# A change to a kernel

A Trainium2 kernel in raw Bass. Each change is traced through the code before it is run; then its result is given, and at the end why.

## The inputs

From the reference program:

~~~python
kernel_name = 'mk_vit_tower_d1_tok_img1024_r4_ebd50e'
~~~

The reference program's inputs, by name, type and shape:

~~~text
x: float32 [64, 3, 256, 256]
L0_tok_scharr: float32 [2, 1, 3, 3]
L0_attn_w: float32 [256]
L0_attn_u: float32 [256]
L0_attn_time_mix_k: float32 [1, 1, 256]
L0_attn_time_mix_v: float32 [1, 1, 256]
L0_attn_time_mix_r: float32 [1, 1, 256]
L0_attn_Wk: float32 [256, 256]
L0_attn_Wv: float32 [256, 256]
L0_attn_Wr: float32 [256, 256]
L0_attn_Wo: float32 [256, 256]
L0_ffn_Wg: float32 [8, 256]
L0_ffn_ln_scale: float32 [8, 256]
L0_ffn_ln_bias: float32 [8, 256]
L0_ffn_W1: float32 [8, 256, 64]
L0_ffn_b1: float32 [8, 64]
L0_ffn_W2: float32 [8, 64, 256]
L0_ffn_b2: float32 [8, 256]
~~~

## The kernel

This version passes the check below. Parts that the changes do not touch are left out, as marked.

~~~python
import concourse.bass as bass
from concourse import mybir
from contextlib import ExitStack
F32 = mybir.dt.float32
F32R = mybir.dt.float32r
BF16 = mybir.dt.bfloat16
ALU = mybir.AluOpType
ACT = mybir.ActivationFunctionType
AXIS_X = mybir.AxisListType.X
GRAY_WEIGHTS = (0.2989, 0.587, 0.114)
LN_EPS = 1e-5
# ... lines 12 to 23 stand in the diff
    def filling(self):
        return isinstance(self.j, int) and UNROLL * self.j + self.u < FFN
    def first(self):
        return isinstance(self.j, int) and UNROLL * self.j + self.u == 0
    def has(self, stage):
        return not isinstance(self.j, int) or 0 <= UNROLL * self.j + self.u - stage < self.pairs
    def buf(self, stage, n=2):
        return (self.u - stage) % n
    def count(self, stage, per_pair, k, back=0):
        v = self.j * (UNROLL * per_pair) + (per_pair * (self.u - stage - back) + k)
        return min(max(0, v), per_pair * self.pairs) if isinstance(v, int) else v
    def dma_count(self, stage, dmas, n=2, back=0):
        v = self.j * (UNROLL // n * 16 * dmas) + 16 * dmas * ((self.u - stage - back) // n + 1)
        return max(0, v) if isinstance(v, int) else v
    def results(self, k, back=0):
        return RESULTS_AHEAD + self.count(FFN, 2, k, back)
def vision_layer(nc, x, scharr, w, u, time_mix_k, time_mix_v, time_mix_r, Wk, Wv, Wr, Wo,
                 Wg, ln_scale, ln_bias, W1, b1, W2, b2, out):
    B, NCOL, T, D = x.shape
    E, _, H = W1.shape
    P = 128
    PAIRS = B // 2
    HALF = T // P
    CH = D // P
    NB = HALF * 2
    NM = E * H // P
    assert T == 256 and D == 256 and NCOL == 3 and E == 8 and E * H == 512
    assert PAIRS % UNROLL == 0 and PAIRS // UNROLL >= 2
# ... lines 52 to 69 stand in the diff
        step_diff = normed
        mixed_hi, mixed_lo = [[sb(f"mixed_{n}_{part}", [P, NB, T], F32R) for n in "kvr"] for part in ("hi", "lo")]
        gap = sb("gap", [P, NB, T])
        v_sb = sb("v_sb", [P, NB, T])
# ... lines 74 to 86 left out
        normed2 = sb("normed2", [P, NB, D])
        normed2_hi = sb("normed2_hi", [P, CH, 2, T], F32R)
        normed2_lo = sb("normed2_lo", [P, CH, 2, T], F32R)
# ... lines 90 to 98 left out
        best = sb("best", [P, NB])
        rank = sb("rank", [P, NB, E])
# ... lines 101 to 109 stand in the diff
        w1_hi, w1_lo = [sb(f"w1_{n}", [P, CH, E * H], F32R) for n in ("hi", "lo")]
        b1_full = sb("b1_full", [P, NM])
        w2_sb = sb("w2_sb", [P, NM, D])
        b2_parts = sb("b2_parts", [P, D], BF16)
        mask_rows = sb("mask_rows", [P, E * H], BF16)
        exp_w = sb("exp_w", [P, CH])
        neg_exp_w = sb("neg_exp_w", [P, CH])
        cap_less_u = sb("cap_less_u", [P, CH])
# ... lines 118 to 127 stand in the diff
        b2_raw = edge[3][:, 2, :]
# ... lines 129 to 141 stand in the diff
        BANK_EDGE, BANK_WO, BANK_K, BANK_V, BANK_R = (0, 1, 2, 3), (4, 5), (6, 7), (0, 1), (7, 0)
        BANK_W = (5, 6, 7, 4)
# ... lines 144 to 159 stand in the diff
        s_normed, s_normed_ps, s_normed_t = sem("normed"), sem("normed_ps"), sem("normed_t")
        s_diff, s_mixed, s_proj_ps = sem("diff"), sem("mixed"), sem("proj_ps")
        s_mixed_hi, s_mixed_lo = sem("mixed_hi_done"), sem("mixed_lo_done")
        s_rwkv_hi, s_rwkv_lo = sem("rwkv_hi_done"), sem("rwkv_lo_done")
        s_v, s_gate = sem("v"), sem("gate")
        s_max, s_gap, s_fresh_arg, s_decay_arg, s_cap_arg, s_exps = [sem(n) for n in (
            "max_done", "gap_done", "fresh_arg", "decay_arg", "cap_arg", "exps")]
        s_den_state, s_den, s_fresh_v, s_num_state = [sem(n) for n in (
            "den_state_done", "den_done", "fresh_v_done", "num_state_done")]
        s_log_den, s_recip, s_bonus_v, s_num, s_gated, s_rwkv = [sem(n) for n in (
# ... lines 170 to 173 left out
        s_shift = sem("shift")
        s_normed_i = (s_normed, s_normed2)
        s_logits_sum = sem("logits_sum")
        s_logits, s_best, s_hits, s_ranked, s_best_rank, s_route, s_route_ps, s_route_t = [sem(n) for n in (
            "logits", "best_done", "hits", "ranked", "best_rank_done", "route", "route_ps", "route_t")]
        s_hidden_ps, s_hidden, s_y_ps, s_result = [sem(n) for n in (
            "hidden_ps", "hidden_done", "y_ps", "result_done")]
        def run_steps(eng, step, setup_before={}):
            for i in range(UNROLL):
# ... lines 183 to 194 stand in the diff
        def _(sp):
            def load_planes(j, c, buf):
                for half in range(HALF):
                    first = j * (UNROLL * 6) + 6 * c
# ... lines 199 to 211 stand in the diff
                     for r, t in zip(ROW_TM, (time_mix_k, time_mix_v, time_mix_r))]
            rows += [(ROW_SCALE, ln_scale.rearrange("e (r c) -> (e r) c", c=P)),
                     (ROW_BIAS, ln_bias.rearrange("e (r c) -> (e r) c", c=P)),
                     (ROW_B1, b1.rearrange("e h -> (e h)").rearrange("(r c) -> r c", c=P))]
# ... lines 216 to 222 stand in the diff
                for ct in range(CH):
                    sp.dma_start(w1_raw[:, ct, :].rearrange("p (e h) -> p e h", e=E),
                                 W1[:, ct * P:(ct + 1) * P, :].rearrange("e p h -> p e h")).then_inc(s_w1_in, 16)
                for i in range(3):
                    sp.dma_start(b2_raw[32 * i:32 * i + E, :], b2).then_inc(s_b2_in, 16)
                sp.dma_start(w_raw[3], Wo.rearrange("(a p) c -> p a c", p=P)).then_inc(s_wo_in, 16)
# ... lines 229 to 256 stand in the diff
                        sp.wait_ge(s_result, at.results(half + 1))
# ... lines 258 to 288 stand in the diff
                pool.memset(t[:, :, 0:1], 0.0)
            for e in range(E):
                pool.memset(descending[:, e:e + 1], float(E - e))
# ... lines 292 to 298 stand in the diff
        def _(dve):
            own = [0]
            def done(ins):
# ... lines 302 to 351 stand in the diff
            def setup_projections():
# ... lines 353 to 359 stand in the diff
                    split_weights(i, 1.0)
                assert own[0] == SETUP_PROJECTIONS
            def setup_first():
# ... lines 363 to 369 left out
            def setup_output_projection():
# ... lines 371 to 375 left out
                for m in range(NM):
                    for i in range(2):
                        rows = slice(64 * i, 64 * i + 64)
                        col = m * E + 2 * m + i
                        ins = dve.tensor_tensor(b1_full[rows, m:m + 1], b1_ps[rows, col:col + 1],
# ... lines 381 to 410 left out
            def residual(half, at):
                dve.wait_ge(s_wo_ps, at.count(PROJ, 2, half + 1))
# ... lines 413 to 432 stand in the diff
                                      AXIS_X, ALU.add).then_inc(s_logits_sum, 1)
                if at.has(EDGE):
                    edge_sum(0, at)
                if at.has(WKV):
                    dve.wait_ge(s_gated, at.count(WKV, 1, 1, back=1))
# ... lines 438 to 440 left out
                if at.has(WKV):
                    dve.wait_ge(s_gap, at.count(WKV, 2, 2, back=1))
# ... lines 443 to 457 left out
                if at.has(FFN):
# ... lines 459 to 475 left out
                    dve.tensor_tensor(groups[:, :, 3, 0:E], rank[:, :, :],
                                      best_rank[:, :].unsqueeze(2).to_broadcast([P, NB, E]),
                                      ALU.not_equal).then_inc(s_route, 1)
                if at.has(PROJ):
                    dve.wait_ge(s_result, at.results(2, back=1))
                    residual(0, at)
                    residual(1, at)
                if at.has(PROJ):
                    dve.wait_ge(s_resid, at.count(PROJ, 2, 2))
                    layer_norm_moments(1, resid[at.buf(PROJ)])
# ... lines 486 to 504 stand in the diff
                    dve.scalar_tensor_tensor(out=neg_shift[:, :], in0=moments[0][:, :, 0], scalar=-1.0,
                                             in1=rstd[0][:, :], op0=ALU.mult, op1=ALU.mult).then_inc(s_shift, 1)
                if at.has(PROJ):
                    dve.wait_ge(s_rstd[1], at.count(PROJ, 1, 1))
                    dve.wait_ge(s_normed2_ps, at.count(PROJ, 2, 2, back=1))
                    for b in range(NB):
# ... lines 511 to 518 stand in the diff
                                           ALU.mult, ALU.add).then_inc(s_den_state, 1)
                    dve.wait_ge(s_v, at.count(WKV, 2, 2))
                    dve.wait_ge(s_den_state, at.count(WKV, 1, 1))
                    dve.tensor_tensor(fresh[:, :, 1:T + 1], fresh[:, :, 1:T + 1], v_sb[:, :, :],
                                      ALU.mult).then_inc(s_fresh_v, 1)
                    dve.wait_ge(s_exps, at.count(WKV, 3, 3))
                    dve.tensor_tensor(den[:, :, :], bonus[:, :, :], den_state[:, :, 0:T],
# ... lines 526 to 533 stand in the diff
                                           ALU.mult, ALU.add).then_inc(s_num_state, 1)
                    dve.wait_ge(s_num_state, at.count(WKV, 1, 1))
# ... lines 536 to 538 left out
                if at.has(PROJ):
                    dve.wait_ge(s_hidden_ps, at.count(FFN, 4, 4))
                    for ct in range(CH):
                        dve.wait_ge(s_normed2_hi, at.count(PROJ, 2, ct + 1))
# ... lines 543 to 545 left out
                if at.has(WKV):
                    dve.wait_ge(s_num, at.count(WKV, 1, 1))
# ... lines 548 to 555 stand in the diff
                        dve.wait_ge(s_y_ps, at.count(FFN, 2, half + 1))
                        dve.tensor_tensor(edge[at.buf(FFN, 4)][:, 2 * half:2 * half + 2, :],
                                          pair_view(bank[BANK_Y[half]]), resid[at.buf(FFN)][:, 2 * half:2 * half + 2, :],
                                          ALU.add).then_inc(s_result, 1)
                if at.has(WKV):
                    dve.wait_ge(s_gated, at.count(WKV, 1, 1))
                    dve.wait_ge(s_recip, at.count(WKV, 1, 1))
                    dve.tensor_tensor(rwkv, bonus[:, :, :], den[:, :, :], ALU.mult).then_inc(s_rwkv, 1)
# ... lines 564 to 580 left out
            def mix(i, at):
                for ct in range(CH):
                    seg = slice(2 * ct, 2 * ct + 2)
                    ins = dve.scalar_tensor_tensor(
# ... lines 585 to 588 left out
            def mixed_rest(i, stage, at):
                dve.wait_ge(s_mixed_hi, at.count(stage, 3, i + 1))
                dve.wait_ge(s_proj_ps, at.count(stage, 6, 2 * i + 2, back=1))
                dve.tensor_tensor(mixed_lo[i][:, :, :], mixed[i], mixed_hi[i][:, :, :].bitcast(F32), ALU.subtract
                                  ).then_inc(s_mixed_lo, 1)
            def flat(t):
# ... lines 595 to 605 stand in the diff
                act.wait_ge(s_moments[i], at.count(stage, 1, 1))
                act.activation(log_var[i][:, :], moments[i][:, :, 1], ACT.Ln, bias=eps[:, i:i + 1],
                               scale=1.0 if i == 0 else 1.0 + LN_EPS).then_inc(s_log_var[i], 1)
                act.wait_ge(s_log_var[i], at.count(stage, 1, 1))
                act.activation(rstd[i][:, :], log_var[i][:, :], ACT.Exp, scale=-0.5).then_inc(s_rstd[i], 1)
# ... lines 611 to 617 stand in the diff
                    act.activation(dst, bank[BANK_EDGE[2 * half + c]][:, :], ACT.Abs).then_inc(s_abs, 1)
# ... lines 619 to 631 stand in the diff
                if at.u == 0:
                    act.preload_act_table_set("natural_log_exp_and_others")
                if at.has(WKV):
                    act.wait_ge(s_mixed_lo, at.count(WKV, 3, 2))
                    copy_v(0, at)
                    act.wait_ge(s_num_state, at.count(WKV, 1, 1, back=1))
# ... lines 638 to 671 left out
                if at.has(EDGE) and (at.has(PROJ) or not at.filling()):
                    reciprocal_std(0, EDGE, at)
                if at.has(PROJ):
# ... lines 675 to 682 stand in the diff
                        act.activation(hidden[:, m, :, :], pair_view(bank[BANK_HIDDEN[m]]), ACT.Gelu,
# ... lines 684 to 687 left out
                if at.has(PROJ):
                    act.wait_ge(s_hidden_ps, at.count(FFN, 4, 4))
                    for ct in range(CH):
                        act.wait_ge(s_normed2_ps, at.count(PROJ, 2, ct + 1))
                        act.activation(normed2_hi[:, ct, :, :], pair_view(bank[BANK_NORMED2[ct]]), ACT.Copy
                                       ).then_inc(s_normed2_hi, 1)
                if at.has(WKV):
# ... lines 695 to 702 stand in the diff
                    act.activation(den[:, :, :], den[:, :, :], ACT.Ln).then_inc(s_log_den, 1)
                    act.wait_ge(s_log_den, at.count(WKV, 1, 1))
                    act.activation(den[:, :, :], den[:, :, :], ACT.Exp, scale=-1.0).then_inc(s_recip, 1)
                if at.has(EDGE):
                    act.wait_ge(s_mixed, at.count(EDGE, 3, 3, back=1))
                    for ct in range(CH):
                        act.wait_ge(s_normed_ps, at.count(EDGE, 2, ct + 1))
                        act.activation(normed_t[:, 2 * ct:2 * ct + 2, 1:T + 1], pair_view(bank[BANK_NORMED[ct]]),
                                       ACT.Copy).then_inc(s_normed_t, 1)
                if at.has(WKV):
                    act.wait_ge(s_wo_ps, at.count(PROJ, 2, 2))
                    act.wait_ge(s_rwkv, at.count(WKV, 1, 1))
                    act.activation(rwkv_hi[:, :, :], rwkv, ACT.Copy).then_inc(s_rwkv_hi, 1)
# ... lines 716 to 718 left out
            def normalise(at):
                act.wait_ge(s_normed_ps, at.count(EDGE, 2, 2, back=1))
                act.wait_ge(s_mixed, at.count(EDGE, 3, 3, back=1))
                act.wait_ge(s_shift, at.count(EDGE, 1, 1))
                for b in range(NB):
# ... lines 724 to 733 stand in the diff
                act.activation(mixed_hi[i][:, :, :], mixed[i], ACT.Copy).then_inc(s_mixed_hi, 1)
# ... lines 735 to 738 left out
            def copy_v(ct, at):
                act.wait_ge(s_proj_ps, at.count(WKV, 6, 3 + ct))
                act.activation(v_sb[:, 2 * ct:2 * ct + 2, :], pair_view(bank[BANK_V[ct]]), ACT.Copy
                               ).then_inc(s_v, 1)
# ... lines 743 to 749 stand in the diff
                for ct in range(CH):
                    for dt in range(CH):
# ... lines 752 to 758 stand in the diff
            for i in range(3):
                ins = transposed_weights(i)
            ins.then_inc(s_pe_setup, 1)
            pe.wait_ge(s_dve_setup, SETUP_CONV)
            def before_projections():
                pe.wait_ge(s_dve_setup, SETUP_PROJECTIONS)
# ... lines 765 to 776 left out
            def before_experts():
                pe.wait_ge(s_w2_in, 16)
                pe.wait_ge(s_cleared, CLEARED_MASK)
            def project(at, i, ct, dst):
                for kt in range(CH):
                    for n, (weights, part) in enumerate(((w_hi, mixed_hi), (w_lo, mixed_hi), (w_hi, mixed_lo))):
                        ins = pe.matmul(dst[:, :], weights[i][:, kt, ct * P:(ct + 1) * P],
                                        part[i][:, 2 * kt:2 * kt + 2, :].rearrange("p i t -> p (i t)"),
                                        start=(kt == 0 and n == 0), stop=(kt == CH - 1 and n == 2))
# ... lines 786 to 793 stand in the diff
                            pe.wait_ge(s_gate, at.count(WKV, 2, 2, back=1))
                        elif n < 3:
# ... lines 796 to 810 stand in the diff
                    project(at, 0, 0, bank[BANK_K[0]])
                    pe.wait_ge(s_gate, at.count(WKV, 2, 1, back=1))
                    if at.has(FFN):
                        pe.wait_ge(s_logits_sum, at.count(FFN, 1, 1))
                    project(at, 0, 1, bank[BANK_K[1]])
                    pe.wait_ge(s_mixed_lo, at.count(WKV, 3, 2))
                    for ct in range(CH):
                        pe.wait_ge(s_abs, at.count(EDGE, 4, ct + 1))
# ... lines 819 to 825 left out
                if at.has(FFN):
                    pe.wait_ge(s_normed2_lo, at.count(FFN, 2, 2))
                    for m in range(NM):
                        ps = bank[BANK_HIDDEN[m]]
# ... lines 830 to 832 left out
                        elif m < 3:
                            pe.wait_ge(s_resid, at.count(PROJ, 2, m))
                        else:
                            pe.wait_ge(s_gap, at.count(WKV, 2, 1))
                        for kt in range(CH):
                            for n, (weights, part) in enumerate(((w1_hi, normed2_hi), (w1_lo, normed2_hi),
                                                                 (w1_hi, normed2_lo))):
                                pe.matmul(ps[:, :], weights[:, kt, m * P:(m + 1) * P],
                                          part[:, kt, :, :].rearrange("p i t -> p (i t)"),
# ... lines 842 to 848 stand in the diff
                                    ins = pe.transpose(route_ps[:, col:col + P], route[:, 2 * half + i, :], ident_bf[:, :])
                            ins.then_inc(s_route_ps, 1)
                        if m == 1:
                            pe.wait_ge(s_route_t, at.count(FFN, 1, 1))
# ... lines 853 to 872 left out
                if at.has(FFN):
                    pe.wait_ge(s_hidden, at.count(FFN, 4, 4))
                    for half in range(HALF):
                        for i in range(2):
                            ps = bank[BANK_Y[half]][:, i * D:(i + 1) * D]
                            rows = slice(half * P, (half + 1) * P)
# ... lines 879 to 889 left out
                if at.has(PROJ):
                    pe.wait_ge(s_normed2_lo, at.count(PROJ, 2, 2))
                    pe.wait_ge(s_gate, at.count(WKV, 2, 1))
                    for half in range(HALF):
                        for i in range(2):
                            rows = slice(half * P, (half + 1) * P)
# ... lines 896 to 901 left out
            def transposed(src, n, ct):
                for i in range(2):
                    for half in range(HALF):
                        col = i * T + half * P
# ... lines 906 to 908 left out
            def output_projection(half, at):
                for i in range(2):
                    for kt in range(CH):
                        for n, (part, weights) in enumerate(((rwkv_hi, w_hi), (rwkv_hi, w_lo), (rwkv_lo, w_hi))):
                            ins = pe.matmul(bank[BANK_WO[half]][:, i * D:(i + 1) * D],
# ... lines 914 to 921 stand in the diff
_OUTS = [((64, 256, 256), 'float32')]
# ... lines 923 to 940 left out
~~~

## The check

Each version is built for the chip and then run in the instruction-level simulator with its race detector on. The run must end, and the outputs must be finite and agree with the reference within bounds. A version can fail by a data race, a semaphore race, a deadlock, NaN or inf, wrong values, a read of memory that it has not written, or a refusal by the build. The simulator fills memory that was never written with NaN and refuses most reads of bytes that still belong to an earlier tile. The race detector takes semaphore waits and drains, with what follows from them, as order. Queue order serves between TensorE's matmuls and transposes, except in the row-tile case below; on another engine it does not order a compute instruction's write after an earlier compute instruction's read, whatever the distance. It also counts as data races, when nothing orders them, two engines on one PSUM bank and 32-partition quadrant, reads included; two matmuls from different row tiles of one tiling mode into one bank and quadrant; and two Pool instructions in which different Q7 cores both read or both write the same 16 partitions, the cores being counted from each operand's start partition. A wait on an engine's compute instruction covers its earlier compute instructions. Most reads of SBUF or PSUM bytes last written under another tensor's name are refused, padding included.

## Change 1, to the kernel above

~~~diff
--- before.py
+++ after.py
@@ -12,12 +12,12 @@
 NEVER = -1e38
 BONUS_CAP = 40.0
 MASK_OUT = -float(2 ** 40)
-GRAY, EDGE, WKV, PROJ, FFN = range(5)
+LOAD, GRAY, EDGE, WKV, PROJ, FFN = range(6)
 RESULTS_AHEAD = 2
 UNROLL = 4
-SETUP_HALO_GRAY, SETUP_HALO, SETUP_IDENT, SETUP_PARAMS = 3, 4, 6, 14
-SETUP_CONV, SETUP_PROJECTIONS, SETUP_EXPERTS, SETUP_ALL = 14, 21, 32, 36
-CLEARED_B2, CLEARED_SHIFT, CLEARED_BUILT_SHIFT, CLEARED_MASK = 1, 2, 5, 8
+SETUP_PARAMS, SETUP_CONV = 7, 7
+SETUP_PROJECTIONS, SETUP_EXPERTS, SETUP_ALL = 14, 25, 29
+CLEARED_B2, CLEARED_IDENT, CLEARED_TAPS, CLEARED_MASK = 1, 3, 7, 10
 class Step:
     def __init__(self, j, u, pairs):
         self.j, self.u, self.pairs = j, u, pairs
@@ -52,18 +52,23 @@
     ROW_W, ROW_U, ROW_TM = 0, 2, (4, 6, 8)
     ROW_SCALE, ROW_BIAS, ROW_B1 = 10, 10 + E * CH, 10 + 2 * E * CH
     ROWS = ROW_B1 + NM
+    ROW_TILE = 32
+    TILES = T // ROW_TILE
+    PITCH = D + 2
+    IMAGE = (T + 2) * PITCH
+    TAPS = 3 * ROW_TILE + 6
+    X_DMAS = 10
     x_planes = x.rearrange("n c h w -> (n c) h w")
-    gray_halo_dram = nc.dram_tensor("gray_halo_dram", [2, P, D + 2], F32).ap()
+    gray_dram = nc.dram_tensor("gray_dram", [2, 2, T + 2, PITCH], F32).ap()
     with ExitStack() as ctx:
         def sb(name, shape, dt=F32):
             return ctx.enter_context(nc.sbuf_tensor(name, shape, dt))
         def sem(name):
             return ctx.enter_context(nc.semaphore(name))
         planes = [sb(f"planes{i}", [P, NB, NCOL, D]) for i in range(2)]
-        gray = sb("gray", [P, NB, D])
-        gray_hi = sb("gray_hi", [P, NB, D + 2], F32R)
-        gray_lo = sb("gray_lo", [P, NB, D + 2], F32R)
-        halo = sb("halo", [P, 2, 2, D], F32R)
+        gray = sb("gray", [P, NB, PITCH])
+        rows_in = sb("rows_in", [P, TILES, 2, D])
+        zero_row = sb("zero_row", [4, PITCH])
         edge = [sb(f"edge{i}", [P, NB, D]) for i in range(4)]
         normed = sb("normed", [P, NB, D])
         normed_t = sb("normed_t", [P, NB, T + 1])
@@ -101,9 +106,8 @@
         best_rank = sb("best_rank", [P, NB])
         ident = sb("ident", [P, P])
         ident_bf = sb("ident_bf", [P, P], BF16)
-        band_hi = sb("band_hi", [P, 6, P], F32R)
-        band_lo = sb("band_lo", [P, 6, P], F32R)
-        band_halo = sb("band_halo", [P, 2 * HALF, P], F32R)
+        taps = sb("taps", [P, 3, ROW_TILE])
+        conv_w = sb("conv_w", [P, 2, ROW_TILE])
         params = sb("params", [P, ROWS])
         w_hi, w_lo = [[sb(f"w_{n}_{p}", [P, CH, D], F32R) for n in "kvro"] for p in ("hi", "lo")]
         wg_parts = sb("wg_parts", [P, CH, 2 * E], F32R)
@@ -118,10 +122,7 @@
         cap = sb("cap", [P, 1])
         eps = sb("eps", [P, 2])
         descending = sb("descending", [P, E])
-        scharr_all = sb("scharr_all", [P, 18])
         scharr_dj = sb("scharr_dj", [P, 6])
-        scharr_hi = sb("scharr_hi", [P, 6], F32R)
-        scharr_lo = sb("scharr_lo", [P, 6], F32R)
         w_raw = [(gate, bonus)[i // 2][:, 2 * (i % 2):2 * (i % 2) + 2, :] for i in range(4)]
         wg_raw = edge[3][0:E, 0, :]
         params_raw = edge[3][0:ROWS, 1, 0:P]
@@ -129,13 +130,7 @@
         b2_rest = edge[3][:, 3, :]
         b2_mid = den_state[:, 0, 0:128].bitcast(BF16)
         w1_raw = hidden[:, 0:2, :, :].rearrange("p a b c -> p a (b c)")
-        halo_planes = v_sb[:, 0:3, :]
-        halo_gray = v_sb[:, 3, :]
-        halo_hi, halo_lo = [t[:, 0, :, :].rearrange("p i t -> p (i t)")[:, 0:D + 2]
-                            for t in (normed2_hi, normed2_lo)]
         w1_scaled = resid[0][:, :, :].rearrange("p (a b) d -> p a (b d)", a=CH)
-        shift = normed2[:, 0:3, 0:P]
-        band = normed[:, 0:3, :].rearrange("p a (b m) -> p (a b) m", b=2)
         bank = [ctx.enter_context(nc.psum_tensor(f"bank{i}", [P, 512], F32)) for i in range(8)]
         logits_parts = bank[7][:, 0:NB * 2 * E].rearrange("p (b e) -> p b e", b=NB)
         route_ps = bank[2][:, 0:256].bitcast(BF16)
@@ -144,16 +139,16 @@
         BANK_HIDDEN, BANK_NORMED2, BANK_Y, BANK_NORMED = (3, 4, 5, 6), (1, 2), (3, 4), (5, 6)
         params_ps, wg_ps, b1_ps = bank[0][:, 0:ROWS], bank[5][:, 0:CH * E], bank[5][:, 64:64 + NM * E]
         planes_in = [sem(f"planes_in{i}") for i in range(2)]
-        s_params_in, s_scharr_in, s_scharr_dj_in = sem("params_in"), sem("scharr_in"), sem("scharr_dj_in")
+        s_params_in, s_scharr_dj_in, s_borders = sem("params_in"), sem("scharr_dj_in"), sem("borders")
         s_wo_in = sem("wo_in")
         s_w_in, s_wg_in, s_w1_in, s_w2_in = sem("w_in"), sem("wg_in"), sem("w1_in"), sem("w2_in")
-        s_b2_in, s_halo_planes_in = sem("b2_in"), sem("halo_planes_in")
+        s_b2_in = sem("b2_in")
         s_cleared, s_built = sem("cleared"), sem("built")
         s_dve_setup, s_act_setup, s_pe_setup = sem("dve_setup"), sem("act_setup"), sem("pe_setup")
-        halo_in = sem("halo_in")
+        gray_out = [sem(f"gray_out{i}") for i in range(2)]
+        s_rows_loaded = sem("rows_loaded")
         stored = [sem(f"stored{i}") for i in range(4)]
-        s_red, s_red_green, s_gray, s_gray_hi, s_gray_lo = [sem(n) for n in (
-            "red", "red_green", "gray_done", "gray_hi_done", "gray_lo_done")]
+        s_red_blue, s_gray = sem("red_blue"), sem("gray_done")
         s_edge_ps, s_abs, s_edge = sem("edge_ps"), sem("abs"), sem("edge_done")
         s_stats, s_moments, s_log_var, s_rstd = [[sem(f"{n}{i}") for i in range(2)] for n in (
             "stats", "moments", "log_var", "rstd")]
@@ -183,12 +178,14 @@
                 if i in setup_before:
                     setup_before[i]()
                 step(Step(0, i, PAIRS))
-            if UNROLL in setup_before:
-                setup_before[UNROLL]()
-            with eng.Fori(1, PAIRS // UNROLL) as j:
+            for i in range(UNROLL):
+                if UNROLL + i in setup_before:
+                    setup_before[UNROLL + i]()
+                step(Step(1, i, PAIRS))
+            with eng.Fori(2, PAIRS // UNROLL) as j:
                 for i in range(UNROLL):
                     step(Step(j, i, PAIRS))
-            for i in range(UNROLL):
+            for i in range(FFN):
                 step(Step(PAIRS // UNROLL, i, PAIRS))
         block = ctx.enter_context(nc.Block())
         @block.sync
@@ -199,13 +196,14 @@
                     src = x_planes[bass.ds(first, 6), half * P:(half + 1) * P, :]
                     sp.dma_start(planes[buf][:, 2 * half:2 * half + 2, :, :].rearrange("p i c w -> p (i c) w"),
                                  src.rearrange("n p w -> p n w")).then_inc(planes_in[buf], 16)
-            for i in range(3):
-                sp.dma_start(halo_planes[:, i, :], x[:, i, P - 1:P + 1, :].rearrange("n r w -> n r w")
-                             ).then_inc(s_halo_planes_in, 16)
-            sp.dma_start(scharr_all[:, :], scharr.rearrange("o i h w -> (o i h w)")
-                         .partition_broadcast(P)).then_inc(s_scharr_in, 16)
-            for i in range(3):
-                sp.dma_start(scharr_dj[32 * i:32 * i + 3, :], scharr.rearrange("o i h w -> w (o i h)"),
+            load_planes(0, 0, 0)
+            for dj in range(3):
+                sp.dma_start(scharr_dj[ROW_TILE * dj:ROW_TILE * (dj + 1), :],
+                             bass.AP(scharr.tensor, dj, [[0, ROW_TILE], [3, 6], [1, 1]]),
+                             allow_slow_non_contiguous=True).then_inc(s_scharr_dj_in, 16)
+            for k in range(2):
+                sp.dma_start(scharr_dj[3 * ROW_TILE + 3 * k:3 * ROW_TILE + 3 * k + 3, :],
+                             bass.AP(scharr.tensor, 0, [[1, 3], [3, 6], [1, 1]]),
                              allow_slow_non_contiguous=True).then_inc(s_scharr_dj_in, 16)
             rows = [(ROW_W, w.rearrange("(r c) -> r c", c=P)), (ROW_U, u.rearrange("(r c) -> r c", c=P))]
             rows += [(r, t.rearrange("a b (r c) -> (a b r) c", c=P))
@@ -216,7 +214,6 @@
             sp.wait_ge(s_cleared, CLEARED_B2)
             for r, src in rows:
                 sp.dma_start(params_raw[r:r + src.shape[0], :], src).then_inc(s_params_in, 16)
-            load_planes(0, 0, 0)
             for src, dst in zip((Wk, Wv, Wr), w_raw):
                 sp.dma_start(dst, src.rearrange("(a p) c -> p a c", p=P)).then_inc(s_w_in, 16)
             def load_later_weights():
@@ -229,28 +226,36 @@
                 sp.dma_start(wg_raw, Wg).then_inc(s_wg_in, 16)
                 sp.dma_start(w2_sb[:, :, :], W2.rearrange("e h d -> (e h) d").rearrange("(m p) d -> p m d", p=P)
                              ).then_inc(s_w2_in, 16)
-            sp.wait_ge(s_cleared, CLEARED_SHIFT)
-            sp.wait_ge(s_dve_setup, SETUP_HALO)
-            for i in range(4):
-                part, rows = i // 2, slice(64 * (i % 2), 64 * (i % 2) + 64)
-                sp.dma_start(gray_halo_dram[part, rows, :], (halo_hi, halo_lo)[part][rows, :].bitcast(F32)
-                             ).then_inc(stored[i], 16)
-            for i in range(4):
-                sp.wait_ge(stored[i], 16)
             sp.wait_ge(s_built, 1)
+            for k in range(2):
+                sp.dma_start(bass.AP(gray_dram.tensor, k * (T + 1) * PITCH, [[IMAGE, 4], [1, PITCH]]),
+                             zero_row[:, :]).then_inc(s_borders, 16)
+            sp.wait_ge(s_borders, 32)
             def step(at):
+                if at.has(LOAD) and not at.first():
+                    sp.wait_ge(s_gray, at.count(LOAD, 1, 1, back=2))
+                    load_planes(at.j, at.u, at.buf(LOAD))
                 if at.has(GRAY):
                     b = at.buf(GRAY)
-                    sp.wait_ge(s_gray, at.count(GRAY, 1, 1, back=2))
-                    if not at.first():
-                        load_planes(at.j, at.u, b)
-                    sp.wait_ge(s_edge_ps, at.count(GRAY, 4, 4, back=1))
-                    for i, part in enumerate((0, 0, 1)):
-                        row = at.j * (UNROLL * 4) + 4 * at.u
-                        src = bass.AP(gray_halo_dram.tensor, part * P * (D + 2) + row * (D + 2),
-                                      [[1, 3], [D + 2, 4], [1, D]])
-                        dst = halo[32 * i:32 * i + 3, :, :, :].bitcast(F32).rearrange("p i r w -> p (i r) w")
-                        sp.dma_start(dst, src).then_inc(halo_in, 16)
+                    sp.wait_ge(s_gray, at.count(GRAY, 1, 1))
+                    for half in range(HALF):
+                        if half == 1:
+                            sp.wait_ge(s_edge_ps, at.count(GRAY, 4, 4, back=1))
+                        dst = gray_dram[b, :, 1 + half * P:1 + (half + 1) * P, :].rearrange("i p w -> p i w")
+                        sp.dma_start(dst, gray[:, 2 * half:2 * half + 2, :]).then_inc(gray_out[b], 16)
+                    sp.wait_ge(gray_out[b], at.dma_count(GRAY, HALF))
+                    for i in range(2):
+                        base = (2 * b + i) * IMAGE
+                        for dj in range(3):
+                            src = bass.AP(gray_dram.tensor, base + PITCH + dj,
+                                          [[PITCH, ROW_TILE], [ROW_TILE * PITCH, TILES], [1, D]])
+                            sp.dma_start(rows_in[ROW_TILE * dj:ROW_TILE * (dj + 1), :, i, :], src
+                                         ).then_inc(s_rows_loaded, 16)
+                        for k in range(2):
+                            src = bass.AP(gray_dram.tensor, base + k * (ROW_TILE + 1) * PITCH,
+                                          [[1, 3], [ROW_TILE * PITCH, TILES], [1, D]])
+                            first = 3 * ROW_TILE + 3 * k
+                            sp.dma_start(rows_in[first:first + 3, :, i, :], src).then_inc(s_rows_loaded, 16)
                 if at.has(FFN):
                     b = at.buf(FFN, 4)
                     for half in range(HALF):
@@ -258,31 +263,39 @@
                         first = at.j * (UNROLL * 2) + 2 * (at.u - FFN)
                         dst = out[bass.ds(first, 2), half * P:(half + 1) * P, :].rearrange("n p w -> p n w")
                         sp.dma_start(dst, edge[b][:, 2 * half:2 * half + 2, :]).then_inc(stored[b], 16)
-            run_steps(sp, step, {1: load_later_weights})
+            run_steps(sp, step, {2: load_later_weights})
             for i in range(4):
-                sp.wait_ge(stored[i], 16 + 16 * HALF * PAIRS // 4)
+                sp.wait_ge(stored[i], 16 * HALF * PAIRS // 4)
         @block.gpsimd
         def _(pool):
             pool.memset(b2_raw, 0.0).then_inc(s_cleared, 1)
-            for t in (halo_hi, halo_lo):
-                pool.memset(t[:, 0:1].bitcast(F32), 0.0)
-                pool.memset(t[:, D + 1:D + 2].bitcast(F32), 0.0)
-            pool.memset(shift, 0.0).then_inc(s_cleared, 1)
-            pool.wait_ge(s_cleared, CLEARED_SHIFT)
+            pool.memset(ident[:, :], 0.0).then_inc(s_cleared, 1)
+            pool.wait_ge(s_cleared, 2)
+            pool.affine_select(out=ident[:, :], in_=ident[:, :], compare_op=ALU.not_equal, fill=1.0,
+                               base=0, pattern=[[-1, P]], channel_multiplier=1).then_inc(s_cleared, 1)
+            pool.memset(taps[:, :, :], 0.0).then_inc(s_cleared, 1)
+            pool.wait_ge(s_cleared, 4)
             for di in range(3):
-                pool.affine_select(out=shift[:, di, :], in_=shift[:, di, :], compare_op=ALU.not_equal, fill=1.0,
-                                   base=1 - di, pattern=[[-1, P]], channel_multiplier=1).then_inc(s_cleared, 1)
+                for dj in range(3):
+                    rows = slice(ROW_TILE * dj, ROW_TILE * (dj + 1))
+                    pool.affine_select(out=taps[rows, di, :], in_=taps[rows, di, :], compare_op=ALU.not_equal,
+                                       fill=1.0, base=1 - di, pattern=[[-1, ROW_TILE]], channel_multiplier=1)
+            pool.memset(taps[3 * ROW_TILE:TAPS, 2, ROW_TILE - 1:ROW_TILE], 1.0).then_inc(s_cleared, 1)
+            pool.wait_ge(s_cleared, 5)
+            pool.memset(taps[3 * ROW_TILE:3 * ROW_TILE + 3, 2, ROW_TILE - 1:ROW_TILE], 0.0).then_inc(s_cleared, 1)
+            pool.wait_ge(s_cleared, 6)
+            pool.memset(taps[3 * ROW_TILE:3 * ROW_TILE + 3, 0, 0:1], 1.0).then_inc(s_cleared, 1)
+            pool.wait_ge(s_cleared, CLEARED_TAPS)
             pool.memset(mask_rows[:, :], MASK_OUT).then_inc(s_cleared, 1)
-            pool.wait_ge(s_cleared, 6)
+            pool.wait_ge(s_cleared, 8)
             pool.affine_select(out=mask_rows[:, :], in_=mask_rows[:, :], compare_op=ALU.is_ge, fill=0.0,
                                base=96 * H, pattern=[[1, E * H]], channel_multiplier=-H).then_inc(s_cleared, 1)
-            pool.wait_ge(s_cleared, 7)
+            pool.wait_ge(s_cleared, 9)
             pool.affine_select(out=mask_rows[:, :], in_=mask_rows[:, :], compare_op=ALU.is_ge, fill=0.0,
                                base=H - 1 - 96 * H, pattern=[[-1, E * H]], channel_multiplier=H).then_inc(s_cleared, 1)
-            pool.memset(halo[:, :, :, :].bitcast(F32), 0.0)
-            for g in (gray_hi, gray_lo):
-                pool.memset(g[:, :, 0:1].bitcast(F32), 0.0)
-                pool.memset(g[:, :, D + 1:D + 2].bitcast(F32), 0.0)
+            pool.memset(zero_row[:, :], 0.0)
+            pool.memset(gray[:, :, 0:1], 0.0)
+            pool.memset(gray[:, :, D + 1:D + 2], 0.0)
             pool.memset(normed_t[:, :, 0:1], 0.0)
             pool.memset(max_state[:, :, 0:1], NEVER)
             for t in (fresh, decay):
@@ -292,7 +305,6 @@
             pool.memset(cap[:, :], BONUS_CAP)
             pool.memset(eps[:, 0:1], LN_EPS)
             pool.memset(eps[:, 1:2], LN_EPS * LN_EPS)
-            pool.memset(band_halo[:, :, :].bitcast(F32), 0.0)
             pool.memset(b2_parts[:, :], 0.0)
             pool.memset(route[:, :, :], 0.0).then_inc(s_built, 1)
         @block.vector
@@ -302,50 +314,22 @@
                 own[0] += 1
                 ins.then_inc(s_dve_setup, 1)
                 dve.wait_ge(s_dve_setup, own[0])
-            dve.wait_ge(s_halo_planes_in, 48)
-            done(dve.tensor_scalar(halo_gray, halo_planes[:, 0, :], GRAY_WEIGHTS[0], None, ALU.mult))
-            for i in (1, 2):
-                done(dve.scalar_tensor_tensor(out=halo_gray, in0=halo_planes[:, i, :], scalar=GRAY_WEIGHTS[i],
-                                              in1=halo_gray, op0=ALU.mult, op1=ALU.add))
-            dve.wait_ge(s_act_setup, 1)
-            done(dve.tensor_tensor(halo_lo[:, 1:D + 1], halo_gray, halo_hi[:, 1:D + 1].bitcast(F32), ALU.subtract))
-            dve.wait_ge(s_scharr_in, 16)
-            dve.wait_ge(s_scharr_dj_in, 48)
-            dve.wait_ge(s_cleared, CLEARED_BUILT_SHIFT)
-            done(dve.tensor_scalar(scharr_all[:, :], scharr_all[:, :], 0.5, None, ALU.mult))
-            for i in range(3):
-                rows = slice(32 * i, 32 * i + 3)
-                dve.tensor_scalar(scharr_dj[rows, :], scharr_dj[rows, :], 0.5, None, ALU.mult)
-            done(dve.tensor_copy(ident[:, :], shift[:, 1, :]))
-            for i in range(3):
-                rows = slice(32 * i, 32 * i + 3)
-                dve.tensor_copy(scharr_hi[rows, :], scharr_dj[rows, :])
+            dve.wait_ge(s_scharr_dj_in, 80)
+            dve.wait_ge(s_cleared, CLEARED_TAPS)
+            done(dve.tensor_scalar(scharr_dj[0:TAPS, :], scharr_dj[0:TAPS, :], 0.5 * GRAY_WEIGHTS[2], None, ALU.mult))
             done(dve.tensor_copy(ident_bf[:, :], ident[:, :]))
-            for i in range(3):
-                rows = slice(32 * i, 32 * i + 3)
-                dve.tensor_tensor(scharr_lo[rows, :], scharr_dj[rows, :], scharr_hi[rows, :].bitcast(F32),
-                                  ALU.subtract)
             for di in range(3):
                 for c in range(2):
-                    for dj in range(3):
-                        weight = scharr_all[:, 9 * c + 3 * di + dj:9 * c + 3 * di + dj + 1]
-                        b = band[:, 3 * c + dj, :]
-                        if di == 0:
-                            ins = dve.tensor_scalar(b, shift[:, di, :], weight, None, ALU.mult)
-                        else:
-                            ins = dve.scalar_tensor_tensor(out=b, in0=shift[:, di, :], scalar=weight, in1=b,
-                                                           op0=ALU.mult, op1=ALU.add)
+                    weight = scharr_dj[0:TAPS, 3 * c + di:3 * c + di + 1]
+                    if di == 0:
+                        ins = dve.tensor_scalar(conv_w[0:TAPS, c, :], taps[0:TAPS, di, :], weight, None, ALU.mult)
+                    else:
+                        ins = dve.scalar_tensor_tensor(out=conv_w[0:TAPS, c, :], in0=taps[0:TAPS, di, :],
+                                                       scalar=weight, in1=conv_w[0:TAPS, c, :],
+                                                       op0=ALU.mult, op1=ALU.add)
                 done(ins)
-            done(dve.tensor_copy(band_hi[:, :, :], band))
-            done(dve.tensor_tensor(band_lo[:, :, :], band, band_hi[:, :, :].bitcast(F32), ALU.subtract))
             dve.wait_ge(s_built, 1)
-            for half, (col, di) in enumerate(((P - 1, 2), (0, 0))):
-                for c in range(2):
-                    for i, part in enumerate((scharr_hi, scharr_lo, scharr_hi)):
-                        rows = slice(32 * i, 32 * i + 3)
-                        ins = dve.tensor_copy(band_halo[rows, 2 * half + c, col:col + 1],
-                                              part[rows, 3 * c + di:3 * c + di + 1].bitcast(F32))
-            done(ins)
+            done(dve.tensor_copy(best_rank[:, 0:1], cap[:, :]))
             dve.wait_ge(s_pe_setup, 1)
             done(dve.tensor_copy(params[:, :], params_ps))
             assert own[0] == SETUP_CONV
@@ -353,7 +337,7 @@
                 dve.tensor_copy(best[:, 0:1], cap[:, :]).then_inc(s_result, RESULTS_AHEAD)
                 dve.tensor_scalar(cap_less_u[:, :], params[:, ROW_U:ROW_U + CH], -1.0, BONUS_CAP,
                                   ALU.mult, ALU.add)
-                dve.wait_ge(s_act_setup, 2)
+                dve.wait_ge(s_act_setup, 1)
                 done(dve.tensor_scalar(neg_exp_w[:, :], exp_w[:, :], -1.0, None, ALU.mult))
                 dve.wait_ge(s_pe_setup, 2)
                 for i in range(3):
@@ -413,20 +397,24 @@
                 dve.tensor_tensor(resid[at.buf(PROJ)][:, 2 * half:2 * half + 2, :], pair_view(bank[BANK_WO[half]]),
                                   edge[at.buf(PROJ, 4)][:, 2 * half:2 * half + 2, :], ALU.add
                                   ).then_inc(s_resid, 1)
-            def gray_and_blue(at):
-                dve.wait_ge(s_red_green, at.count(GRAY, 1, 1))
-                dve.scalar_tensor_tensor(out=gray[:, :, :], in0=planes[at.buf(GRAY)][:, :, 2, :],
-                                         scalar=GRAY_WEIGHTS[2], in1=gray[:, :, :],
+            def gray_of(at):
+                b = at.buf(GRAY)
+                dve.wait_ge(planes_in[b], at.dma_count(GRAY, HALF))
+                dve.wait_ge(gray_out[1 - b], at.dma_count(GRAY, HALF, back=1))
+                dve.scalar_tensor_tensor(out=gray[:, :, 1:D + 1], in0=planes[b][:, :, 0, :],
+                                         scalar=GRAY_WEIGHTS[0] / GRAY_WEIGHTS[2], in1=planes[b][:, :, 2, :],
+                                         op0=ALU.mult, op1=ALU.add).then_inc(s_red_blue, 1)
+                dve.wait_ge(s_red_blue, at.count(GRAY, 1, 1))
+                dve.scalar_tensor_tensor(out=gray[:, :, 1:D + 1], in0=planes[b][:, :, 1, :],
+                                         scalar=GRAY_WEIGHTS[1] / GRAY_WEIGHTS[2], in1=gray[:, :, 1:D + 1],
                                          op0=ALU.mult, op1=ALU.add).then_inc(s_gray, 1)
-            def gray_rest(at):
-                dve.wait_ge(s_gray_hi, at.count(GRAY, 1, 1))
-                dve.tensor_tensor(gray_lo[:, :, 1:D + 1], gray[:, :, :], gray_hi[:, :, 1:D + 1].bitcast(F32),
-                                  ALU.subtract).then_inc(s_gray_lo, 1)
             def edge_sum(half, at):
                 dve.wait_ge(s_abs, at.count(EDGE, 4, 2 * half + 2))
                 hh = edge[at.buf(EDGE, 4)][:, 2 * half:2 * half + 2, :].rearrange("p i w -> p (i w)")
                 dve.tensor_tensor(hh, hh, abs_a[:, half, :], ALU.add).then_inc(s_edge, 1)
             def step(at):
+                if at.has(GRAY):
+                    gray_of(at)
                 if at.has(FFN):
                     dve.wait_ge(s_logits, at.count(FFN, 1, 1))
                     dve.tensor_reduce(logits[:, :, :], logits_parts.rearrange("p b (n e) -> p b e n", n=2),
@@ -486,19 +474,12 @@
                     dve.wait_ge(s_stats[1], at.count(PROJ, 1, 1))
                 if at.has(EDGE):
                     dve.wait_ge(s_stats[0], at.count(EDGE, 1, 1))
-                if at.has(GRAY):
-                    b = at.buf(GRAY)
-                    dve.wait_ge(s_red, at.count(GRAY, 1, 1))
-                    dve.scalar_tensor_tensor(out=gray[:, :, :], in0=planes[b][:, :, 1, :], scalar=GRAY_WEIGHTS[1],
-                                             in1=gray[:, :, :], op0=ALU.mult, op1=ALU.add).then_inc(s_red_green, 1)
+                if at.has(WKV):
+                    mixed_rest(2, WKV, at)
                 if at.has(EDGE):
                     aggregate(0)
                 if at.has(PROJ):
                     aggregate(1)
-                if at.has(WKV):
-                    mixed_rest(2, WKV, at)
-                if at.has(GRAY) and at.filling():
-                    gray_and_blue(at)
                 if at.has(EDGE):
                     dve.wait_ge(s_normed, at.count(EDGE, 1, 1, back=1))
                     dve.wait_ge(s_rstd[0], at.count(EDGE, 1, 1))
@@ -511,8 +492,6 @@
                         ins = dve.tensor_scalar(normed2[:, b, :], resid[at.buf(PROJ)][:, b, :],
                                                 moments[1][:, b, 0:1], rstd[1][:, b:b + 1], ALU.subtract, ALU.mult)
                     ins.then_inc(s_normed2, 1)
-                if at.has(GRAY) and not at.filling():
-                    gray_and_blue(at)
                 if at.has(WKV):
                     dve.wait_ge(s_exps, at.count(WKV, 3, 2))
                     dve.tensor_tensor_scan(flat(den_state), flat(decay), flat(fresh), 0.0,
@@ -526,8 +505,6 @@
                                       ALU.add).then_inc(s_den, 1)
                     dve.tensor_tensor(bonus[:, :, :], bonus[:, :, :], v_sb[:, :, :], ALU.mult
                                       ).then_inc(s_bonus_v, 1)
-                if at.has(GRAY) and at.filling():
-                    gray_rest(at)
                 if at.has(WKV):
                     dve.wait_ge(s_fresh_v, at.count(WKV, 1, 1))
                     dve.tensor_tensor_scan(flat(num_state), flat(decay), flat(fresh), 0.0,
@@ -548,8 +525,6 @@
                     dve.wait_ge(s_gate, at.count(WKV, 2, 2))
                     dve.scalar_tensor_tensor(out=bonus[:, :, :], in0=gate[:, :, :], scalar=1.0, in1=bonus[:, :, :],
                                              op0=ALU.add, op1=ALU.mult).then_inc(s_gated, 1)
-                if at.has(GRAY) and not at.filling():
-                    gray_rest(at)
                 if at.has(FFN):
                     dve.wait_ge(s_resid, at.count(FFN, 2, 2))
                     for half in range(HALF):
@@ -595,11 +570,9 @@
                 return t[:, :, :].rearrange("p s t -> p (s t)")
             def pair_view(ps):
                 return ps[:, :].rearrange("p (i w) -> p i w", i=2)
-            run_steps(dve, step, {1: setup_first, 2: setup_output_projection})
+            run_steps(dve, step, {2: setup_first, 3: setup_output_projection})
         @block.scalar
         def _(act):
-            act.wait_ge(s_dve_setup, SETUP_HALO_GRAY)
-            act.activation(halo_hi[:, 1:D + 1], halo_gray, ACT.Copy).then_inc(s_act_setup, 1)
             act.wait_ge(s_dve_setup, SETUP_PARAMS)
             act.activation(exp_w[:, :], params[:, ROW_W:ROW_W + CH], ACT.Exp).then_inc(s_act_setup, 1)
             def reciprocal_std(i, stage, at):
@@ -611,7 +584,7 @@
             def absolute(half, at):
                 b = at.buf(EDGE, 4)
                 act.wait_ge(s_rwkv, at.count(PROJ, 1, 1))
-                act.wait_ge(stored[b], 16 + at.dma_count(FFN, 2, n=4, back=1))
+                act.wait_ge(stored[b], at.dma_count(FFN, HALF, n=4, back=1))
                 for c, dst in enumerate((abs_a[:, half, :], edge[b][:, 2 * half:2 * half + 2, :]
                                          .rearrange("p i w -> p (i w)"))):
                     act.wait_ge(s_edge_ps, at.count(EDGE, 4, 2 * half + c + 1))
@@ -619,13 +592,6 @@
             def step(at):
                 if at.has(EDGE):
                     absolute(0, at)
-                if at.has(GRAY):
-                    b = at.buf(GRAY)
-                    act.wait_ge(planes_in[b], at.dma_count(GRAY, 2))
-                    act.wait_ge(s_gray_lo, at.count(GRAY, 1, 1, back=1))
-                    act.activation(gray[:, :, :], planes[b][:, :, 0, :], ACT.Copy, scale=GRAY_WEIGHTS[0]
-                                   ).then_inc(s_red, 1)
-                if at.has(EDGE):
                     absolute(1, at)
                 if at.has(WKV):
                     mixed_high(2, WKV, at)
@@ -675,8 +641,6 @@
                     reciprocal_std(1, PROJ, at)
                 if at.has(EDGE) and at.filling():
                     normalise(at)
-                if at.has(GRAY) and at.filling():
-                    gray_high(at)
                 if at.has(FFN):
                     for m in range(NM):
                         act.wait_ge(s_hidden_ps, at.count(FFN, 4, m + 1))
@@ -695,8 +659,6 @@
                     gate_of(1, at)
                 if at.has(EDGE) and not at.filling():
                     normalise(at)
-                if at.has(GRAY) and not at.filling():
-                    gray_high(at)
                 if at.has(WKV):
                     act.preload_act_table_set("natural_log_exp_and_others")
                     act.wait_ge(s_den, at.count(WKV, 1, 1))
@@ -724,10 +686,6 @@
                     ins = act.activation(normed[:, b, :], edge[at.buf(EDGE, 4)][:, b, :], ACT.Identity,
                                          bias=neg_shift[:, b:b + 1], scale=rstd[0][:, b:b + 1])
                 ins.then_inc(s_normed, 1)
-            def gray_high(at):
-                act.wait_ge(s_gray, at.count(GRAY, 1, 1))
-                act.wait_ge(s_edge_ps, at.count(GRAY, 4, 4, back=1))
-                act.activation(gray_hi[:, :, 1:D + 1], gray[:, :, :], ACT.Copy).then_inc(s_gray_hi, 1)
             def mixed_high(i, stage, at):
                 act.wait_ge(s_proj_ps, at.count(stage, 6, 2 * i + 2, back=1))
                 act.wait_ge(s_mixed, at.count(stage, 3, i + 1))
@@ -743,7 +701,7 @@
             def pair_view(ps):
                 return ps[:, :].rearrange("p (i w) -> p i w", i=2)
             act.wait_ge(s_dve_setup, SETUP_CONV)
-            run_steps(act, step, {2: lambda: act.wait_ge(s_dve_setup, SETUP_PROJECTIONS)})
+            run_steps(act, step, {3: lambda: act.wait_ge(s_dve_setup, SETUP_PROJECTIONS)})
         @block.tensor
         def _(pe):
             def transposed_weights(i):
@@ -752,7 +710,7 @@
                         ins = pe.transpose(bank[BANK_W[i]][:, ct * D + dt * P:ct * D + (dt + 1) * P],
                                            w_raw[i][:, dt, ct * P:(ct + 1) * P], ident[:, :])
                 return ins
-            pe.wait_ge(s_dve_setup, SETUP_IDENT)
+            pe.wait_ge(s_cleared, CLEARED_IDENT)
             pe.wait_ge(s_params_in, 16 * 8)
             pe.transpose(params_ps, params_raw, ident[0:ROWS, 0:ROWS]).then_inc(s_pe_setup, 1)
             pe.wait_ge(s_w_in, 48)
@@ -786,8 +744,7 @@
                 ins.then_inc(s_proj_ps, 1)
             def step(at):
                 if at.has(EDGE):
-                    pe.wait_ge(s_gray_lo, at.count(EDGE, 1, 1))
-                    pe.wait_ge(halo_in, at.count(EDGE, 48, 48))
+                    pe.wait_ge(s_rows_loaded, at.count(EDGE, 16 * X_DMAS, 16 * X_DMAS))
                     for n in range(2 * HALF):
                         half, c = divmod(n, 2)
                         if n == 0:
@@ -796,15 +753,11 @@
                             pe.wait_ge(s_normed2_lo, at.count(PROJ, 2, n, back=1))
                         else:
                             pe.wait_ge(s_result, at.results(1, back=1))
-                        ps = bank[BANK_EDGE[n]]
-                        for dj in range(3):
-                            for i, (weights, part) in enumerate(((band_hi, gray_hi), (band_lo, gray_hi),
-                                                                 (band_hi, gray_lo))):
-                                pe.matmul(ps[:, :], weights[:, 3 * c + dj, :],
-                                          part[:, 2 * half:2 * half + 2, dj:dj + D],
-                                          start=(dj == 0 and i == 0), stop=False)
-                        pe.matmul(ps[:, :], band_halo[:, 2 * half + c, :], halo[:, :, 1 - half, :],
-                                  start=False, stop=True).then_inc(s_edge_ps, 1)
+                        for q in range(4):
+                            rows = rows_in[0:TAPS, 4 * half + q, :, :].rearrange("p i w -> p (i w)")
+                            ins = pe.matmul(bank[BANK_EDGE[n]][ROW_TILE * q:ROW_TILE * (q + 1), :],
+                                            conv_w[0:TAPS, c, :], rows, start=True, stop=True)
+                        ins.then_inc(s_edge_ps, 1)
                 if at.has(WKV):
                     pe.wait_ge(s_mixed_lo, at.count(WKV, 3, 1))
                     pe.wait_ge(s_normed_t, at.count(WKV, 2, 2))
@@ -842,7 +795,7 @@
                                           start=(kt == 0 and n == 0), stop=False)
                         if m == 0:
                             pe.wait_ge(s_route, at.count(FFN, 1, 1))
-                            pe.wait_ge(s_abs, at.count(EDGE, 4, 3))
+                            pe.wait_ge(s_abs, at.count(EDGE, 4, 4))
                             for i in range(2):
                                 for half in range(HALF):
                                     col = i * T + half * P
@@ -914,8 +867,8 @@
                                             part[:, 2 * kt + i, half * P:(half + 1) * P], weights[3][:, kt, :],
                                             start=(kt == 0 and n == 0), stop=(kt == CH - 1 and n == 2))
                 ins.then_inc(s_wo_ps, 1)
-            run_steps(pe, step, {2: before_projections, 3: lambda: pe.wait_ge(s_dve_setup, SETUP_ALL),
-                                 UNROLL: before_experts})
+            run_steps(pe, step, {3: before_projections, 4: lambda: pe.wait_ge(s_dve_setup, SETUP_ALL),
+                                 5: before_experts})
 _INS = ['x', 'L0_tok_scharr', 'L0_attn_w', 'L0_attn_u', 'L0_attn_time_mix_k', 'L0_attn_time_mix_v',
         'L0_attn_time_mix_r', 'L0_attn_Wk', 'L0_attn_Wv', 'L0_attn_Wr', 'L0_attn_Wo', 'L0_ffn_Wg',
         'L0_ffn_ln_scale', 'L0_ffn_ln_bias', 'L0_ffn_W1', 'L0_ffn_b1', 'L0_ffn_W2', 'L0_ffn_b2']
~~~

### Trace

1. Hunks in order.
- Constants: new stage LOAD=0, so GRAY=1, EDGE=2, WKV=3, PROJ=4, FFN=5; new SETUP_* and CLEARED_* values.
- `gray_dram` [2,2,258,258] replaces `gray_halo_dram`; TAPS=102, PITCH=258, X_DMAS=10.
- SBUF: `gray` padded to 258; new `rows_in`, `zero_row`, `taps`, `conv_w`; hi/lo, halo and band tensors go.
- Semaphores: new `s_borders`, `gray_out[2]`, `s_rows_loaded`, `s_red_blue`.
- `run_steps`: eight unrolled steps, `Fori(2, 8)`, five tail steps.
- SP: early `load_planes(0,0,0)`, five `scharr_dj` DMAs, border DMAs, gray store and `rows_in` gather; `stored` loses its offset of 16.
- Pool: builds `ident` and `taps`; clears `zero_row` and the `gray` borders.
- DVE: builds `conv_w`; `gray_of` opens the step; `mixed_rest(2)` moves ahead of `aggregate`.
- ACT: gray work removed; setup hooks shift by one.
- PE: four column-tile fp32 matmuls per edge bank; `s_abs` wait 3 becomes 4; hooks shift.

2. Steps. B=64, PAIRS=32. Global step g=4j+u runs 0..7, 8..31, 32..36. FFN of pair 31 falls on g=36, which is covered. Inside the loop g≥8, so every `back=` count is non-negative. Hooks 4 and 5 fire in the second unrolled block.

3. Setup counts. `s_cleared`: b2 1, ident memset 2, select 3, taps memset 4, then 5, 6, 7, mask 8, 9, 10. This matches 1, 3, 7, 10. DVE `done` calls: scale 1, `ident_bf` 2, three `di` 5, `best_rank` 6, `params` 7, equal to SETUP_CONV. All later constants dropped by 7 (21→14, 32→25, 36→29). `s_scharr_dj_in`: 3+2 DMAs give 80. `s_act_setup` now has one increment, waited as 1.

4. Pool on `taps`. Question: does any pair of Pool instructions meet the rule on different Q7 cores, counted from each operand's start partition, both reading or both writing the same 16 partitions? The full memset starts at 0 (core k on 16k..16k+15) and is closed by `pool.wait_ge(s_cleared, 4)`. The nine `affine_select` start at 0, 32, 64. Those with the same `dj` share a start, so the same core meets the same partitions; those with different `dj` use disjoint partitions, and no two share bytes. The memsets start at 96, on partitions no select touches. They overlap each other at [96:99, 2, 31] and are ordered by the waits on 5 and 6. DVE's wait on 7 covers the uncounted selects, since a wait on an instruction covers earlier ones. The later Pool instructions start at partition 0 on other tensors, after the wait on 7.

5. Start partitions. The Pool operands start at 0, 32, 64, 96; `taps[96:102]` and `taps[96:99]` both start at 96. The `conv_w` instructions have all inputs and the pointer scalar at partition 0. The DMAs into partitions 96 and 99 are not engine operands. Matmul outputs start at PSUM partitions 0, 32, 64, 96 with M=32, N=512 fp32 (one bank), K=102 from partition 0: one row tile, four column tiles. The Trainium skill, "PSUM — Partial Sum Buffer", states that `first_mm` clears only the quadrants written and that column tiles may share a bank; its warning concerns row tiles, and one row tile is used here.

6. Convolution values. `scharr_dj[32dj+p, k]` reads offset dj+3k, so column 3c+di holds scharr[c,di,dj]; partitions 96+3k+dj read offset dj+3·col likewise. The select fills 1 where `1-di + p - m` is 0, so p=m+di-1, the formula the old `shift` used. For dj=1 and 2 this needs the channel index counted from the operand's start partition; the Trainium skill does not say. If it were absolute, rows 32..95 would get almost no taps and the values would be wrong. This stays open. `rows_in[32dj+p, t, i]` reads padded row 1+32t+p from column dj, that is image row 32t+p. Partitions 96..98 read padded row 32t (image row 32t−1), tapped at di=0, m=0. Partitions 99..101 read padded row 32t+33, tapped at di=2, m=31. Tile 4·half+q lands on partitions 32q.., image row 128·half+32q+m. Gray is divided by GRAY_WEIGHTS[2] and the scale `0.5 * GRAY_WEIGHTS[2]` restores it. Largest offset: base+(33+224)·258+2+255 = base+IMAGE−1, in bounds.

7. First writers. `gray_dram` rows 0 and 257 of all four images come from `zero_row` (after `s_built`, closed by `s_borders` 32). Rows 1..256 come from `gray`, all 258 columns; its borders are Pool memsets ahead of `s_built`, which SP and DVE both wait on. `rows_in` partitions 0..101 are fully written and only `0:TAPS` is read; the same holds for `conv_w` and `scharr_dj`.

8. `planes`. SP at g loads pair g into buffer u%2 after `s_gray` ≥ g−1, which says pair g−2 (same buffer) is consumed; g=1 gives 0. `gray_of` for pair p waits `planes_in[b]` ≥ 32(p//2+1): p=0 32, p=2 64, p=3 (j=1, u=0) 64+32·0=64, p=31 512. The next load into b waits for this pair's `s_gray`, so no later increment fills the count.

9. `gray` and `gray_dram`. DVE overwrites `gray` for p after `gray_out[1-b]` ≥ 32((p−1)//2+1): p=0 0, p=1 32, p=3 (j=1, u=0) 64−32+0... precisely 64+32·((−2)//2+1)=64, pair 2's store on buffer 0, correct. SP stores half 0 of pair p over `gray_dram[b]`, last read by pair p−2's gather. For pair p−1 SP waited `s_edge_ps` ≥ 4(p−1), all matmuls of pair p−2, which followed PE's wait on those loads. Ordered.

10. `rows_in`, single buffer. The gather for p follows `sp.wait_ge(s_edge_ps, at.count(GRAY, 4, 4, back=1))` = 4p and `gray_out[b]` at its full count. PE waits `s_rows_loaded` ≥ 160(p+1): 160, …, 5120; 2·(3+2)=10 DMAs per pair. Pair p+1's DMAs cannot issue before PE passes that wait.

11. Deadlock. At step g: DVE `gray_of` (pair g−1) needs SP step g−1 only. SP step g needs `s_gray` from DVE step g and `s_edge_ps` of pair g−2 from PE step g, which needs SP step g−1's gather. ACT's `stored` wait needs pair g−6's store, SP step g−1. `load_later_weights` precedes SP step 2, ahead of PE hook 3. No cycle appears. The moved `mixed_rest(2)` waits on `mixed_high(2)`, early in ACT's step and ahead of `reciprocal_std`.

12. Removed waits. `s_gray_lo`, `halo_in`, `s_red` guarded removed tensors. PE's edge block keeps its bank waits. `ident` reaches PE by `CLEARED_IDENT`; `ident_bf` by SETUP_CONV. The raised `s_abs` wait keeps the write to bank 2 behind both reads. The bodies of `setup_first` and `setup_output_projection` are partly left out. SBUF shrinks overall: `rows_in` adds 16 KiB, the removed hi/lo, halo and band tensors free more.

13. Weighing. No certain fault was found. Open risks, by order met: a build refusal of the column-tiled fp32 matmul or the hand-built patterns, then the channel origin of `affine_select`, then unseen setup lines. The riskiest new access is the gather overwriting `rows_in`, closed by `sp.wait_ge(s_edge_ps, at.count(GRAY, 4, 4, back=1))`. The forecast is a pass.

Verdict before the run: it passes the check (chance of passing: 62 in 100).

### Result

The version passed the check. It also gave the right result on a Trainium2 chip.

## Why change 1 passed

A near version failed with a data race:

~~~text
RaceCondition: Serialization hazard (Pool instruction with Q7 core 0 writing SBUF partitions 96-111 then Pool instruction with Q7 core 6 writing SBUF partitions 96-111): the earlier instruction is Pool instruction #21 and engine Pool is only synchronized with Pool instructions through #19 when the current instruction issues; two Q7 cores both reading, or both writing, the same 16 SBUF partitions at the same time can corrupt data and hang the Pool engine (seen on trn2 hardware). Make the Pool engine wait for the earlier instruction's completion before it issues the current one.
Earlier instruction:
[cut]
~~~

From that version to this one:

~~~diff
--- before.py
+++ after.py
@@ -240,7 +240,8 @@
                     sp.wait_ge(s_gray, at.count(GRAY, 1, 1))
                     for half in range(HALF):
+                        if half == 1:
+                            sp.wait_ge(s_edge_ps, at.count(GRAY, 4, 4, back=1))
                         dst = gray_dram[b, :, 1 + half * P:1 + (half + 1) * P, :].rearrange("i p w -> p i w")
                         sp.dma_start(dst, gray[:, 2 * half:2 * half + 2, :]).then_inc(gray_out[b], 16)
-                    sp.wait_ge(s_edge_ps, at.count(GRAY, 4, 4, back=1))
                     sp.wait_ge(gray_out[b], at.dma_count(GRAY, HALF))
                     for i in range(2):
@@ -283,5 +284,7 @@
             pool.wait_ge(s_cleared, 5)
             pool.memset(taps[3 * ROW_TILE:3 * ROW_TILE + 3, 2, ROW_TILE - 1:ROW_TILE], 0.0).then_inc(s_cleared, 1)
+            pool.wait_ge(s_cleared, 6)
             pool.memset(taps[3 * ROW_TILE:3 * ROW_TILE + 3, 0, 0:1], 1.0).then_inc(s_cleared, 1)
+            pool.wait_ge(s_cleared, CLEARED_TAPS)
             pool.memset(mask_rows[:, :], MASK_OUT).then_inc(s_cleared, 1)
             pool.wait_ge(s_cleared, 8)
@@ -472,10 +475,10 @@
                 if at.has(EDGE):
                     dve.wait_ge(s_stats[0], at.count(EDGE, 1, 1))
+                if at.has(WKV):
+                    mixed_rest(2, WKV, at)
                 if at.has(EDGE):
                     aggregate(0)
                 if at.has(PROJ):
                     aggregate(1)
-                if at.has(WKV):
-                    mixed_rest(2, WKV, at)
                 if at.has(EDGE):
                     dve.wait_ge(s_normed, at.count(EDGE, 1, 1, back=1))
~~~

The weakest place was the Pool set-up of `taps`, where three memsets start at partition 96. The message states the rule: two Q7 cores both writing the same 16 SBUF partitions need a wait between the instructions. The rule speaks of partitions, not of tensors. The check counts cores from each operand's start partition. A memset on `taps[3 * ROW_TILE:3 * ROW_TILE + 3, 0, 0:1]` therefore writes partitions 96-111 as core 0. `pool.memset(mask_rows[:, :], MASK_OUT)` starts at partition 0 and writes the same group as core 96/16 = 6.

In the near version the last wait before the `mask_rows` memset was `pool.wait_ge(s_cleared, 5)`, which left the two later memsets at partition 96 open. This fits the message: core 0, then core 6, synchronized through #19 with #21 earlier. The message is cut, so the pair is likely the last `taps` memset and the `mask_rows` memset.

`pool.wait_ge(s_cleared, CLEARED_TAPS)`, value 7, closes it: the last `taps` memset is the seventh increment, and the wait covers the earlier instructions. The added wait on 6 alone would leave that memset open (not run).

The Trainium skill, "GPSIMD Engine Reference", states that consecutive Pool instructions are no barrier between cores. The message reports harm seen on trn2.

The trace in hindsight. Step 4 decided it: "after the wait on 7" is the closing line, though step 13 ranked the `rows_in` gather as riskiest instead. Step 4's "ordered by the waits on 5 and 6" is loose: only the first two memsets share [96:99, 2, 31], and the wait on 5 orders them. Step 9's first form "64−32+0" gives 32; the corrected 64+32·0 = 64 is right. The result settles step 6's channel origin, since the values were right in the simulator and on the chip, and shows that the build accepts the column-tiled fp32 matmuls. Step 3's later constants rested on left-out set-up lines. Step 12 has two slips. `s_red` ordered ACT's write of `gray`, which stays, so it did not guard a removed tensor. Of the four reads in `absolute` only the third takes bank 2, so the old `s_abs` wait on 3 already covered it.

To carry over. When a change adds Pool instructions whose operand starts at a partition other than 0, count the Q7 cores from each start partition and check that a Pool wait that covers the earlier instruction, or an explicit drain of Pool, stands between any two Pool instructions in which different cores both read or both write the same 16 partitions, whatever tensors they name.
